# A change to a kernel

A Trainium2 kernel in Tile for eight cores. Each change is traced through the code before it is run; then its result is given, and at the end why.

## The reference

~~~python
import numpy as np
import jax
import jax.numpy as jnp
def _softmax(x, axis=-1):
    return jax.nn.softmax(x, axis=axis)
def _gelu(x):
    return jax.nn.gelu(x, approximate=True)
def _silu(x):
    return jax.nn.silu(x)
def _sigmoid(x):
    return jax.nn.sigmoid(x)
def _layernorm(x, axis=-1, eps=1e-05):
    m = jnp.mean(x, axis=axis, keepdims=True)
    v = jnp.var(x, axis=axis, keepdims=True)
    return (x - m) / jnp.sqrt(v + eps)
def _scatter_add(tgt, idx, src, axis=0):
    return tgt.at[idx].add(src)
def _segment_sum(src, seg, n):
    return jax.ops.segment_sum(src, seg, n)
kernel_name = 'mk_xattn_ffn_d1_seqx_r4_90878f'
def setup_float32(seed: int=0):
    np.random.seed(seed)
    _w = jnp.asarray
    def _rec_inputs():
        import jax
        import jax.numpy as jnp
        _rk = jax.random.key(0)
        x = -0.0002928 + 1 * jax.random.normal(jax.random.fold_in(_rk, 1), (32, 112, 256), jnp.float32)
        _lenS = 112 - jax.random.randint(jax.random.fold_in(_rk, 7), (32,), 0, max(1, 112 // 4) + 1, jnp.int32)
        _lenS2 = 375 - jax.random.randint(jax.random.fold_in(_rk, 8), (32,), 0, max(1, 375 // 4) + 1, jnp.int32)
        _ctx_768P = jax.random.normal(jax.random.fold_in(_rk, 11), (32, 16, 192), jnp.float32)
        _ctx_768c = jax.random.dirichlet(jax.random.fold_in(_rk, 511), 0.3 * jnp.ones((16,), jnp.float32), (32, 375))
        _ctx_768t = jnp.einsum('bsk,bkd->bsd', _ctx_768c, _ctx_768P)
        _ctx_768t = _ctx_768t * jax.lax.rsqrt(jnp.mean(jnp.square(_ctx_768t)) + 1e-12) * 0.953939
        ctx_768 = 2.09791e-05 + 1.00001 * (_ctx_768t + 0.3 * jax.random.normal(jax.random.fold_in(_rk, 611), (32, 375, 192), jnp.float32))
        return (x, ctx_768)
    x, ctx_768 = _rec_inputs()
    def _L0_xattn_setup():
        import jax, jax.numpy as jnp
        import numpy as np
        B, LQ, LKV = (2, 512, 512)
        C, CTX, H, DK = (256, 192, 16, 64)
        SCALE = DK ** (-0.5)
        key = jax.random.key(0)
        kx, ky, kq, kkv, kp, kb = jax.random.split(key, 6)
        return {'x': jax.random.normal(kx, (B, LQ, C), dtype=jnp.float32), 'y': jax.random.normal(ky, (B, LKV, CTX), dtype=jnp.float32), 'Wq': jax.random.normal(kq, (C, H * DK), dtype=jnp.float32) * C ** (-0.5), 'Wkv': jax.random.normal(kkv, (CTX, 2 * H * DK), dtype=jnp.float32) * CTX ** (-0.5), 'Wproj': jax.random.normal(kp, (H * DK, C), dtype=jnp.float32) * (H * DK) ** (-0.5), 'bproj': jax.random.normal(kb, (C,), dtype=jnp.float32) * 0.01}
    _L0_xattn_all = _L0_xattn_setup()
    _L0_xattn_in = {k: v for k, v in _L0_xattn_all.items() if k in ('Wq', 'Wkv', 'Wproj', 'bproj')}
    del _L0_xattn_all
    def _L0_ffn_setup():
        import jax, jax.numpy as jnp
        import numpy as np
        FF_DIM = 512
        TOP_K = 2
        key = jax.random.key(0)
        k1, k2, k3, k4 = jax.random.split(key, 4)
        B, S, D, E, F = (2, 512, 256, 8, FF_DIM)
        std = 0.006
        return {'x': jax.random.normal(k1, (B, S, D), dtype=jnp.float32), 'gate_w': jax.random.normal(k2, (D, E), dtype=jnp.float32) * 0.02, 'gate_up_w': jax.random.normal(k3, (E, D, 2 * F), dtype=jnp.float32) * std, 'down_w': jax.random.normal(k4, (E, F, D), dtype=jnp.float32) * std}
    _L0_ffn_all = _L0_ffn_setup()
    _L0_ffn_in = {k: v for k, v in _L0_ffn_all.items() if k in ('gate_w', 'gate_up_w', 'down_w')}
    del _L0_ffn_all
    return {'x': x, 'ctx_768': ctx_768, 'L0_xattn_Wq': _L0_xattn_in['Wq'], 'L0_xattn_Wkv': _L0_xattn_in['Wkv'], 'L0_xattn_Wproj': _L0_xattn_in['Wproj'], 'L0_xattn_bproj': _L0_xattn_in['bproj'], 'L0_ffn_gate_w': _L0_ffn_in['gate_w'], 'L0_ffn_gate_up_w': _L0_ffn_in['gate_up_w'], 'L0_ffn_down_w': _L0_ffn_in['down_w']}
def reference_float32(x, ctx_768, L0_xattn_Wq, L0_xattn_Wkv, L0_xattn_Wproj, L0_xattn_bproj, L0_ffn_gate_w, L0_ffn_gate_up_w, L0_ffn_down_w):
    import jax
    import jax.numpy as jnp
    def _L0_xattn_ref(x, y, Wq, Wkv, Wproj, bproj):
        import jax, jax.numpy as jnp
        import numpy as np
        B, LQ, LKV = (2, 512, 512)
        C, CTX, H, DK = (256, 192, 16, 64)
        SCALE = DK ** (-0.5)
        b, lq, _ = x.shape
        lkv = y.shape[1]
        q = (x @ Wq).reshape(b, lq, H, DK).transpose(0, 2, 1, 3)
        kv = (y @ Wkv).reshape(b, lkv, 2, H, DK).transpose(2, 0, 3, 1, 4)
        k, v = (kv[0], kv[1])
        atten = jax.nn.softmax(jnp.einsum('bhid,bhjd->bhij', q, k) * SCALE, axis=-1)
        res = jnp.einsum('bhij,bhjd->bhid', atten, v)
        res = res.transpose(0, 2, 1, 3).reshape(b, lq, H * DK)
        out = res @ Wproj + bproj
        return out
    def _L0_ffn_ref(x, gate_w, gate_up_w, down_w):
        import jax, jax.numpy as jnp
        import numpy as np
        FF_DIM = 512
        TOP_K = 2
        B, S, D = x.shape
        E = gate_up_w.shape[0]
        F = down_w.shape[1]
        x_flat = x.reshape(B * S, D)
        router_logits = x_flat @ gate_w
        router_probs = jax.nn.softmax(router_logits, axis=-1)
        top_k_probs, top_k_idx = jax.lax.top_k(router_probs, TOP_K)
        top_k_probs = top_k_probs / jnp.sum(top_k_probs, axis=-1, keepdims=True)
        gate_up = jnp.einsum('nd,edh->enh', x_flat, gate_up_w)
        gate_out = gate_up[..., :F]
        up_out = gate_up[..., F:]
        hidden = jax.nn.silu(gate_out) * up_out
        expert_out = jnp.einsum('enf,efd->end', hidden, down_w)
        out_t = jnp.transpose(expert_out, (1, 0, 2))
        sel = jnp.take_along_axis(out_t, top_k_idx[:, :, None], axis=1)
        output = jnp.sum(sel * top_k_probs[:, :, None], axis=1)
        return output.reshape(B, S, D)
    x = x + _L0_xattn_ref(_layernorm(x, axis=-1), ctx_768, L0_xattn_Wq, L0_xattn_Wkv, L0_xattn_Wproj, L0_xattn_bproj)
    x = x + _L0_ffn_ref(_layernorm(x, axis=-1), L0_ffn_gate_w, L0_ffn_gate_up_w, L0_ffn_down_w)
    return x
_drawn_inputs = setup_float32
def setup_float32(seed=0):
    import zlib
    import numpy as np
    out = dict(_drawn_inputs(seed))
    spreads = {}
    factors = {'L0_xattn_bproj': 6.152,
     'L0_ffn_gate_w': 8.0,
     'L0_ffn_gate_up_w': 8.0,
     'L0_ffn_down_w': 8.0}
    for name, (base, spread) in spreads.items():
        noise = np.random.default_rng([zlib.crc32(name.encode()), seed]).standard_normal(out[name].shape)
        drawn = base * np.exp(spread * noise) if base else spread * noise
        out[name] = jnp.asarray(drawn.astype(out[name].dtype))
    for name, factor in factors.items():
        out[name] = (out[name] * factor).astype(out[name].dtype)
    return out
def setup_inputs():
    return {k: jnp.asarray(v).astype(jnp.bfloat16) for k, v in setup_float32(0).items()}
def reference(**inputs):
    out = reference_float32(**{k: v.astype(jnp.float32) for k, v in inputs.items()})
    return jax.tree.map(lambda v: v.astype(jnp.bfloat16), out)
~~~

## The kernel

This version passes the check below. Lines that stand in the diff are not repeated here, as marked.

~~~python
import concourse.bass as bass
import concourse.tile as tile
from concourse import mybir
from concourse.dve_ops import TENSOR_MUL_SAT
from concourse.masks import make_identity, make_upper_triangular
F32 = mybir.dt.float32
BF = mybir.dt.bfloat16
ALU = mybir.AluOpType
ACT = mybir.ActivationFunctionType
AX = mybir.AxisListType
PSUM = bass.MemoryType.PSUM
EPS = 1e-5
ET = mybir.EngineType
I32 = mybir.dt.int32
F16 = mybir.dt.float16
U32 = mybir.dt.uint32
CAP = 224
BIG = 3.0e38
def input_shard_spec():
    ax = ("core_a", "core_b", "hbm")
    return {"x": (ax, None, None), "ctx_768": (ax, None, None)}
def kernel(tc, ins, outs):
    nc = tc.nc
    x, y = ins["x"], ins["ctx_768"]
    wq, wkv, wpr, bpr = (ins["L0_xattn_" + k] for k in ("Wq", "Wkv", "Wproj", "bproj"))
    wg, wgu, wd = (ins["L0_ffn_" + k] for k in ("gate_w", "gate_up_w", "down_w"))
    out = outs[0]
    NB, Q, D = 4, 112, 256
    T = NB * Q
    with (
        tc.sbuf_pool(name="const", bufs=1) as const,
        tc.sbuf_pool(name="small", bufs=4) as small,
    ):
      with (
        tc.sbuf_pool(name="attn", bufs=1) as attn,
# ... lines 36 to 41 stand in the diff
        yr = y[:, :, :].rearrange("b (p j) c -> p b (j c)", j=3)
        xr = x[:, :, :].rearrange("b q d -> q b d")
        wk_sb = attn.tile([128, 3, 1024], BF, name="wk_sb")
        wv_sb = attn.tile([128, 3, 1024], BF, name="wv_sb")
        wkr = wkv[:, 0:1024].rearrange("(s p) n -> p s n", p=64)
        wvr = wkv[:, 1024:2048].rearrange("(s p) n -> p s n", p=64)
        wq_sb = attn.tile([128, 2, 1024], BF, name="wq_sb")
        wpr_sb = attn.tile([128, 8, D], BF, name="wpr_sb")
        bpr_sb = attn.tile([Q, D], BF, name="bpr_sb")
        wg_sb = const.tile([128, 2, 8], BF, name="wg_sb")
        nc.sync.dma_start(out=y_sb[:, 0:2], in_=yr[:, 0:2])
        nc.scalar.dma_start(out=wk_sb[:64, :, :512], in_=wkr[:, :, :512])
        nc.sync.dma_start(out=wk_sb[64:, :, :512], in_=wkr[:, :, :512])
        nc.scalar.dma_start(out=x_sb[:], in_=xr)
        nc.sync.dma_start(out=wk_sb[:64, :, 512:], in_=wkr[:, :, 512:])
        nc.sync.dma_start(out=wk_sb[64:, :, 512:], in_=wkr[:, :, 512:])
        nc.scalar.dma_start(out=wq_sb[:], in_=wq[:, :].rearrange("(k p) n -> p k n", p=128))
        nc.sync.dma_start(out=wv_sb[:64], in_=wvr)
        nc.sync.dma_start(out=wv_sb[64:], in_=wvr)
        nc.sync.dma_start(out=y_sb[:, 2:4], in_=yr[:, 2:4])
        nc.sync.dma_start(out=bpr_sb[:], in_=bpr[:].unsqueeze(0).broadcast_to([Q, D]))
        nc.sync.dma_start(out=wpr_sb[:], in_=wpr[:, :].rearrange("(k p) n -> p k n", p=128))
        nc.sync.dma_start(out=wg_sb[:], in_=wg[:, :].rearrange("(k p) n -> p k n", p=128))
        wgu_sb, wd_sb = [], []
        for e in range(8):
            a = const.tile([128, 2, 1024], BF, name=f"wgu{e}")
            b = const.tile([128, 4, D], BF, name=f"wd{e}")
            nc.sync.dma_start(out=a[:], in_=wgu[e].rearrange("(k p) n -> p k n", p=128))
# ... lines 70 to 98 stand in the diff
        xT = attn.tile([128, 2, T], BF, name="xT")
        qT = attn.tile([128, 8, T], BF, name="qT")
# ... lines 101 to 116 stand in the diff
            tc.manual_schedule(engines={mybir.EngineType.PE}),
        ):
            def ty(p):
                for s in range(3):
                    ps = at.tile([128, 3, 128], BF, name="ps_at")
# ... lines 122 to 136 stand in the diff
                    for i in range(2):
                        r = slice(64 * i, 64 * i + 64)
                        nc.tensor.matmul(ps[:125, i, :], lhsT=yT[r, p, s, j * 125 : j * 125 + 125], rhs=wv_sb[r, s, hf * 512 : hf * 512 + 512], start=s == 0, stop=s == 2)
                for i, f in ((0, A), (1, V)):
                    f(vv[p][:, i, j, hf * 8 : hf * 8 + 8, :64], ps[:125, i, :].rearrange("p (h d) -> p h d", d=64))
            def s_unit(b, c):
                s = pair.tile([128, 2, 512], F32, name="ps_pair")
                for j in range(3):
                    for i in range(2):
                        r = slice(64 * i, 64 * i + 64)
                        nc.tensor.matmul(s[:, i, j * Q : j * Q + Q], lhsT=kT[b // 2][r, c, b % 2, j * 125 : j * 125 + 128], rhs=qT[r, c, b * Q : b * Q + Q], start=True, stop=True)
                p = pp.tile([125, 2, 336], BF, name="p")
                nc.scalar.activation(p[:], s[:125, :, :336], ACT.Exp, scale=0.125)
                return p[:].rearrange("p i n -> p (i n)")
            def pv_unit(b, g, ps2, o_sb):
                ob = at.tile([128, 4, 65], F32, name="ps_at")
                for cc in range(2):
                    for i in range(2):
                        h = 4 * g + 2 * cc + i
                        for j in range(3):
# ... lines 157 to 165 stand in the diff
                ps = at.tile([128, 8, Q], BF, name="ps_at")
                for c in range(8):
                    nc.tensor.transpose(ps[:, c, :], of[:, c * 128 : c * 128 + 128], ident[:Q, :Q])
                A(oT[b][:], ps[:])
            def post_p(b):
                pr = at.tile([128, D], F32, name="ps_at")
# ... lines 172 to 203 stand in the diff
                nc.scalar.activation(th[:], d12[:], ACT.Tanh, scale=0.5)
                nc.gpsimd.tensor_scalar(w12[:, b, 0:1], th[:], 0.5, 0.5, ALU.mult, ALU.add)
                nc.gpsimd.tensor_scalar(w12[:, b, 1:2], th[:], -0.5, 0.5, ALU.mult, ALU.add)
# ... lines 207 to 283 stand in the diff
                        for f in range(4):
                            nc.tensor.matmul(ps[:, d, :CAP].shape_from_register(rp_[e]), lhsT=wd_sb[e][:, f, d * 128 : d * 128 + 128], rhs=h[e][:, f, :CAP].shape_from_register(rp_[e]), start=f == 0, stop=f == 3)
                    ys = yss[e % 2]
# ... lines 287 to 302 stand in the diff
                        nc.tensor.transpose(pt_ps[:Q, st, t, :], pw[:, t, st * Q : st * Q + Q], ident[:Q, :Q])
                pt = pts[g]
                V(pt, pt_ps[:Q])
                down(7)
                yield
                y_ps = at.tile([128, 4, D], BF, name="ps_at")
                for st in range(4):
                    for d in range(2):
                        nc.tensor.transpose(y_ps[:Q, st, d * 128 : d * 128 + 128], yT[:, d, st * Q : st * Q + Q], ident[:])
                y2 = y2s[g]
                A(y2[:, 0:2], y_ps[:Q, 0:2])
                V(y2[:, 2:4], y_ps[:Q, 2:4])
                yield
                rs = late.tile([Q, 2, D], BF, name=f"res{g}")
                for t in range(2):
                    cps = at.tile([128, D], F32, name="ps_at")
                    for st in range(4):
                        nc.tensor.matmul(cps[:Q], lhsT=pt[:, st, t, :], rhs=y2[:, st, :], start=st == 0, stop=st == 3)
                    nc.vector.tensor_tensor(rs[:, t, :], cps[:Q], x1[:, b0 + t, :], ALU.add)
                res.append(rs)
            oT, xt2, res = {}, {}, []
# ... lines 324 to 358 stand in the diff
            v0 = [lambda j=j, hf=hf: v_unit(0, j, hf) for hf in range(2) for j in range(3)]
            v1 = [lambda j=j, hf=hf: v_unit(1, j, hf) for hf in range(2) for j in range(3)]
            def pv(b, g):
                if g == 0:
                    osb[b] = work.tile([Q, 16, 64], BF, name="o_sb")
                pv_unit(b, g, [P[b, 2 * g], P[b, 2 * g + 1]], osb[b])
            def phase(b, units, early):
                n = len(units)
                done = 0
                for c in range(8):
                    P[b, c] = s_unit(b, c)
                    while done < min(n, ((c + 1) * n + 7) // 8):
                        units[done]()
                        done += 1
                    for f in early.get(c, []):
                        f()
            L = lambda f, *a: lambda: f(*a)
            phase(0, v0 + k1[:3], {})
            phase(1, k1[3:], {1: [L(pv, 0, 0)], 3: [L(pv, 0, 1)], 5: [L(pv, 0, 2)], 7: [L(pv, 0, 3)]})
            phase(2, v1[:3], {1: [L(pv, 1, 0), L(post_t, 0)], 3: [L(pv, 1, 1), L(post_p, 0)], 5: [L(pv, 1, 2)], 6: [L(post_x, 0)], 7: [L(pv, 1, 3), L(post_r, 0)]})
            phase(3, v1[3:], {0: [L(post_t, 1)], 1: [L(pv, 2, 0), L(post_p, 1)], 3: [L(pv, 2, 1), L(post_x, 1)], 4: [L(post_r, 1)], 5: [L(pv, 2, 2)], 6: [], 7: [L(pv, 2, 3)]})
            r0 = route(0)
            post_t(2)
            pv(3, 0)
            post_p(2)
            pv(3, 1)
            G = moe(0, *r0)
            step = lambda n=1: [next(G, None) for _ in range(n)]
            step(1)
            pv(3, 2)
            step(1)
            pv(3, 3)
            post_x(2)
            step(1)
            post_t(3)
            post_r(2)
            step(1)
            post_p(3)
            step(5)
            post_x(3)
            step(1)
            post_r(3)
            step(4)
            r1 = route(1)
            step(20)
            for _ in moe(1, *r1):
                pass
        for g in range(2):
            every = evs[g]
            with tc.collective(replica_groups=[list(range(8))], shared_outs=[every], sems=1) as cc:
                (recv,) = cc.sems
                cc.remote_dma_broadcast_einops(every, res[g][:], remote_sem=recv, repeat="R p b f -> S p R b f")
                cc.wait_inc(recv, 16, acquire=[every])
            for b, eng in ((0, nc.sync), (1, nc.scalar)):
                eng.dma_start(out=out[:, :, :].rearrange("(r g b) q d -> g b q r d", r=8, g=2)[g, b], in_=every[:, :, b, :])
~~~

## The check

Each version is built for the chip and then run in the instruction-level simulator with its race detector on. The run must end, and the outputs must be finite and agree with the reference within bounds. A version can fail by a data race, a semaphore race, a deadlock, NaN or inf, wrong values, a read of memory that it has not written, or a refusal by the build. The simulator fills memory that was never written with NaN and refuses most reads of bytes that still belong to an earlier tile. Tile gives a tile its slot at its first write; tiles of one tag take their slots in the order in which the code first writes them, while other ready work may be reordered; a deadlock over slots is found when the kernel is built.

## Change 1, to the kernel above

~~~diff
--- before.py
+++ after.py
@@ -36,6 +36,7 @@
         tc.sbuf_pool(name="work", bufs=3) as work,
         tc.sbuf_pool(name="pp", bufs=17) as pp,
         tc.sbuf_pool(name="late", bufs=1) as late,
+        tc.sbuf_pool(name="mo", bufs=1) as mo,
       ):
         x_sb = attn.tile([Q, NB, D], BF, name="x_sb")
         y_sb = attn.tile([125, NB, 576], BF, name="y_sb")
@@ -70,29 +71,28 @@
             nc.sync.dma_start(out=b[:], in_=wd[e].rearrange("(k p) n -> p k n", p=128))
             wgu_sb.append(a)
             wd_sb.append(b)
+        tri = const.tile([Q, Q], BF, name="tri")
+        ones = const.tile([Q, Q], BF, name="ones")
+        iof = attn.tile([Q, 448], F32, name="iof")
+        io448 = const.tile([Q, 448], F16, name="io448")
+        io8 = const.tile([Q, 8], F32, name="io8")
+        warm = attn.tile([128, 512], BF, name="warm")
+        nc.vector.memset(warm[:], 0.0)
         ident = const.tile([128, 128], BF, name="ident")
         make_identity(nc, ident[:])
-        mhalf = const.tile([Q, 1], F32, name="mhalf")
+        mhalf = const.tile([Q, NB], F32, name="mhalf")
         nc.gpsimd.memset(mhalf[:], -0.5)
-        tri = const.tile([Q, Q], BF, name="tri")
-        make_upper_triangular(nc, tri[:], 1.0, diag=False)
-        ones = const.tile([Q, Q], BF, name="ones")
-        nc.gpsimd.memset(ones[:], 1.0)
-        iof = const.tile([Q, 448], F32, name="iof")
-        nc.gpsimd.iota(iof[:], pattern=[[1, 448]], base=0, channel_multiplier=0, allow_small_or_imprecise_dtypes=True)
-        io448 = const.tile([Q, 448], F16, name="io448")
-        nc.gpsimd.tensor_copy(io448[:], iof[:])
-        io1 = const.tile([Q, CAP], BF, name="io1")
-        nc.gpsimd.tensor_scalar_add(io1[:], iof[:, :CAP], 1.0)
         V, A = nc.vector.tensor_copy, nc.scalar.copy
+        def rstd(dst, var):
+            nc.gpsimd.tensor_scalar_add(dst, var, EPS)
+            nc.gpsimd.tensor_tensor(dst, dst, mhalf[:, : dst.shape[1]], ALU.pow)
         def layernorm(src, dst):
             st = small.tile([Q, 6], F32, name="st")
             nc.vector.bn_stats(out=st[:], in_=src)
             mv = small.tile([Q, 2], F32, name="mv")
             nc.vector.bn_aggr(out=mv[:], in_=st[:])
             rs = small.tile([Q, 1], F32, name="rs")
-            nc.gpsimd.tensor_scalar_add(mv[:, 1:2], mv[:, 1:2], EPS)
-            nc.gpsimd.tensor_tensor(rs[:], mv[:, 1:2], mhalf[:], ALU.pow)
+            rstd(rs[:], mv[:, 1:2])
             nc.vector.tensor_scalar(dst, src, mv[:, 0:1], rs[:], ALU.subtract, ALU.mult)
         yT = attn.tile([128, 2, 3, 375], BF, name="yT")
         xb = const.tile([Q, NB, D], F32, name="xb")
@@ -101,16 +101,14 @@
         kT = [attn.tile([128, 8, 2, 384], BF, name=f"kT{p}") for p in range(2)]
         vv = [attn.tile([125, 2, 3, 16, 65], BF, name=f"vv{p}") for p in range(2)]
         x1 = const.tile([Q, NB, D], F32, name="x1")
-        xnk = const.tile([128, NB, D], BF, name="xnk")
-        nc.gpsimd.memset(xnk[96:128], 0.0)
-        pd = const.tile([128, 2, 8, CAP], BF, name="pd")
-        nc.gpsimd.memset(pd[96:128], 0.0)
-        sc = const.tile([Q, NB, 16], BF, name="sc")
-        oh = const.tile([Q, NB, 2, 8], F32, name="oh")
+        xnk = const.tile([Q, NB, D], BF, name="xnk")
+        sc = const.tile([Q, NB, 2, 8], BF, name="sc")
+        rall = const.tile([Q, NB, 16], F32, name="rall")
+        oh = const.tile([Q, NB, 2, 2, 8], BF, name="oh")
         w12 = const.tile([Q, NB, 2], F32, name="w12")
         for p in range(2):
-            nc.gpsimd.memset(kT[p][:, :, :, 375:384], 0.0)
-            nc.gpsimd.memset(vv[p][:, :, :, :, 64:65], 1.0)
+            nc.vector.memset(kT[p][:, :, :, 375:384], 0.0)
+            nc.vector.memset(vv[p][:, :, :, :, 64:65], 1.0)
         with (
             tc.tile_pool(name="pair", bufs=3, space=PSUM) as pair,
             tc.tile_pool(name="at", bufs=2, space=PSUM) as at,
@@ -122,15 +120,18 @@
                     for j in range(3):
                         for i in range(2):
                             nc.tensor.transpose(ps[64 * i : 64 * i + 64, j, :125], y_sb[:, 2 * p + i, j * 192 + s * 64 : j * 192 + s * 64 + 64], ident[:125, :125])
-                    V(yT[:, p, s, :].rearrange("p (j n) -> p j n", j=3), ps[:, :, :125])
+                    (A if s == 1 else V)(yT[:, p, s, :].rearrange("p (j n) -> p j n", j=3), ps[:, :, :125])
             def k_unit(p, c):
                 ps = pair.tile([128, 2, 512], F32, name="ps_pair")
                 for s in range(3):
                     for i in range(2):
                         r = slice(64 * i, 64 * i + 64)
                         nc.tensor.matmul(ps[:, i, :375], lhsT=wk_sb[r, s, c * 128 : c * 128 + 128], rhs=yT[r, p, s, :], start=s == 0, stop=s == 2)
-                A(kT[p][:, c, 0, :375], ps[:, 0, :375])
-                V(kT[p][:, c, 1, :375], ps[:, 1, :375])
+                if p == 0:
+                    A(kT[p][:, c, 0, :375], ps[:, 0, :375])
+                    V(kT[p][:, c, 1, :375], ps[:, 1, :375])
+                else:
+                    V(kT[p][:, c, :, :375], ps[:, :, :375])
             def v_unit(p, j, hf):
                 ps = pair.tile([128, 2, 512], F32, name="ps_pair")
                 for s in range(3):
@@ -157,9 +158,9 @@
                             o0 = i * 336 + j * Q
                             m = min(128, 672 - o0)
                             nc.tensor.matmul(ob[:m, 2 * cc + i, :], lhsT=ps2[cc][:, o0 : o0 + m], rhs=vv[b // 2][:, b % 2, j, h, :], start=j == 0, stop=j == 2)
-                rl = small.tile([Q, 4, 1], F32, name="rl")
-                nc.vector.reciprocal(rl[:], ob[:Q, :, 64:65])
-                nc.vector.tensor_tensor(o_sb[:, 4 * g : 4 * g + 4, :], ob[:Q, :, :64], rl[:].broadcast_to([Q, 4, 64]), ALU.mult)
+                rl = rall[:, b, 4 * g : 4 * g + 4].unsqueeze(2)
+                nc.vector.reciprocal(rl, ob[:Q, :, 64:65])
+                nc.vector.tensor_tensor(o_sb[:, 4 * g : 4 * g + 4, :], ob[:Q, :, :64], rl.broadcast_to([Q, 4, 64]), ALU.mult)
             def post_t(b):
                 of = osb[b][:].rearrange("q h d -> q (h d)")
                 oT[b] = work.tile([128, 8, Q], BF, name="oT")
@@ -172,32 +173,26 @@
                 for c in range(8):
                     nc.tensor.matmul(pr[:Q], lhsT=oT[b][:, c, :], rhs=wpr_sb[:, c, :], start=c == 0, stop=c == 7)
                 nc.vector.tensor_tensor(x1[:, b, :], pr[:Q], xb[:, b, :], ALU.add)
-                layernorm(x1[:, b, :], xnk[:Q, b, :])
+                layernorm(x1[:, b, :], xnk[:, b, :])
             def post_x(b):
                 ps = at.tile([128, 2, Q], BF, name="ps_at")
                 for k in range(2):
-                    nc.tensor.transpose(ps[:, k, :], xnk[:Q, b, k * 128 : k * 128 + 128], ident[:Q, :Q])
+                    nc.tensor.transpose(ps[:, k, :], xnk[:, b, k * 128 : k * 128 + 128], ident[:Q, :Q])
                 xt2[b] = work.tile([128, 2, Q], BF, name="xt2")
                 V(xt2[b][:], ps[:])
             def post_r(b):
                 lg = at.tile([128, 8], F32, name="ps_at")
                 for k in range(2):
                     nc.tensor.matmul(lg[:Q], lhsT=xt2[b][:, k, :], rhs=wg_sb[:, k, :], start=k == 0, stop=k == 1)
-                ls = small.tile([Q, 8], F32, name="ls")
-                V(ls[:], lg[:Q])
                 m8 = small.tile([Q, 8], F32, name="m8")
-                nc.vector.max(m8[:], ls[:])
+                nc.vector.max(m8[:], lg[:Q])
                 ix = small.tile([Q, 8], U32, name="ix")
-                nc.vector.max_index(ix[:], m8[:], ls[:])
-                ixf = small.tile([Q, 2], F32, name="ixf")
-                V(ixf[:], ix[:, 0:2])
-                i8 = iof[:, 0:8]
-                gt = small.tile([Q, 8], F32, name="gt")
-                for k in range(2):
-                    nc.vector.tensor_scalar(oh[:, b, k, :], i8, ixf[:, k : k + 1], None, ALU.is_equal)
-                nc.vector.tensor_scalar(gt[:], i8, ixf[:, 0:1], None, ALU.is_gt)
-                nc.vector.tensor_tensor(sc[:, b, 0:8], oh[:, b, 0, :], oh[:, b, 1, :], ALU.add)
-                nc.vector.scalar_tensor_tensor(sc[:, b, 8:16], i8, ixf[:, 1:2], gt[:], ALU.is_gt, ALU.add)
+                nc.vector.max_index(ix[:], m8[:], lg[:Q])
+                ixb = ix[:, 0:2].unsqueeze(2).broadcast_to([Q, 2, 8])
+                i8 = io8[:].unsqueeze(1).broadcast_to([Q, 2, 8])
+                nc.vector.tensor_tensor(oh[:, b, 0], i8, ixb, ALU.is_equal)
+                nc.vector.tensor_tensor(oh[:, b, 1], i8, ixb, ALU.is_gt)
+                nc.vector.tensor_tensor(sc[:, b], oh[:, b, :, 0, :], oh[:, b, :, 1, :], ALU.add)
                 d12 = small.tile([Q, 1], F32, name="d12")
                 nc.vector.tensor_tensor(d12[:], m8[:, 0:1], m8[:, 1:2], ALU.subtract)
                 th = small.tile([Q, 1], F32, name="th")
@@ -207,77 +202,74 @@
             def route(g):
                 b0, b1 = 2 * g, 2 * g + 1
                 rp = at.tile([128, 3, 16], F32, name="ps_at")
-                mm = lambda o, l, r, st, sp_: nc.tensor.matmul(o, lhsT=l[:], rhs=r, start=st, stop=sp_)
-                sl, cu = slice(0, 8), slice(8, 16)
-                mm(rp[:Q, 2, :], ones, sc[:, b0, :], True, False)
-                mm(rp[:Q, 2, :], ones, sc[:, b1, :], False, True)
-                mm(rp[:Q, 0, sl], tri, sc[:, b0, sl], True, True)
-                mm(rp[:Q, 1, sl], tri, sc[:, b1, sl], True, False)
-                mm(rp[:Q, 1, sl], ones, sc[:, b0, sl], False, True)
-                mm(rp[:Q, 0, cu], tri, sc[:, b0, sl], True, False)
-                mm(rp[:Q, 0, cu], ones, sc[:, b0, cu], False, False)
-                mm(rp[:Q, 0, cu], ones, sc[:, b1, cu], False, True)
-                mm(rp[:Q, 1, cu], tri, sc[:, b1, sl], True, False)
-                mm(rp[:Q, 1, cu], ones, sc[:, b0, sl], False, False)
-                mm(rp[:Q, 1, cu], ones, sc[:, b0, cu], False, False)
-                mm(rp[:Q, 1, cu], ones, sc[:, b1, cu], False, True)
+                f16 = lambda b: sc[:, b].rearrange("q a e -> q (a e)")
+                def mm(o, *ops):
+                    for i, (l, r) in enumerate(ops):
+                        nc.tensor.matmul(o, lhsT=l[:], rhs=r, start=i == 0, stop=i == len(ops) - 1)
+                mm(rp[:Q, 0, 8:16], (tri, sc[:, b0, 0]), (ones, sc[:, b0, 1]), (ones, sc[:, b1, 1]))
+                mm(rp[:Q, 1, 8:16], (tri, sc[:, b1, 0]), (ones, sc[:, b0, 0]), (ones, sc[:, b0, 1]), (ones, sc[:, b1, 1]))
+                mm(rp[:Q, 2, :], (ones, f16(b0)), (ones, f16(b1)))
+                po = small.tile([Q, 2, 2, 8], F32, name="po")
+                for k in range(2):
+                    nc.vector.tensor_tensor(po[:, :, k, :], rp[:Q, 0:2, 8:16], oh[:, b0 : b0 + 2, 0, k, :], ALU.mult)
+                ps = small.tile([Q, 2, 2], F32, name="pos")
+                nc.vector.tensor_reduce(ps[:], po[:], AX.X, ALU.add)
+                pw, pu = pws[g], pus[g]
+                for t in range(2):
+                    pa, pb = pabs[t]
+                    for k, p in ((0, pa), (1, pb)):
+                        nc.vector.tensor_scalar(p, io448[:], ps[:, t, k : k + 1], None, ALU.is_equal)
+                    nc.vector.tensor_tensor(pu[:, t, :], pa, pb, ALU.add)
                 cn = small.tile([1, 16], I32, name="cn")
                 nc.vector.tensor_scalar_max(cn[:, 0:8], rp[0:1, 2, 0:8], 1.0)
                 V(cn[:, 8:16], rp[0:1, 2, 8:16])
-                rk = small.tile([Q, 2, 8], F32, name="rk")
-                nc.vector.scalar_tensor_tensor(rk[:], rp[:Q, 0:2, 0:8], 1.0, sc[:, b0 : b0 + 2, 0:8], ALU.add, ALU.mult)
-                po = small.tile([Q, 2, 2, 8], F32, name="po")
-                for k in range(2):
-                    nc.vector.tensor_tensor(po[:, :, k, :], rp[:Q, 0:2, 8:16], oh[:, b0 : b0 + 2, k, :], ALU.mult)
-                ps = small.tile([Q, 2, 2], F32, name="pos")
-                nc.vector.tensor_reduce(ps[:], po[:], AX.X, ALU.add)
-                for e in range(8):
-                    for t in range(2):
-                        nc.vector.tensor_scalar(pd[:Q, t, e, :], io1[:], rk[:, t, e : e + 1], None, ALU.is_equal)
-                pw = pws[g]
                 for t in range(2):
                     pa, pb = pabs[t]
-                    for k, p in ((0, pa), (1, pb)):
-                        nc.vector.tensor_scalar(p, io448[:], ps[:, t, k : k + 1], w12[:, b0 + t, k : k + 1], ALU.is_equal, ALU.mult)
-                    nc.vector.tensor_tensor(pw[:, t, :], pa, pb, ALU.add)
-                return cn, pw
-            def moe(g, cn, pw):
+                    nc.gpsimd.tensor_scalar(pa, pa, w12[:, b0 + t, 0:1], None, ALU.mult)
+                    nc.gpsimd.tensor_scalar(pb, pb, w12[:, b0 + t, 1:2], None, ALU.mult)
+                    nc.gpsimd.tensor_tensor(pw[:, t, :], pa, pb, ALU.add)
+                return cn, pw, pu
+            def moe(g, cn, pw, pu):
                 b0 = 2 * g
+                _, off = nc.values_load_multi_w_load_instructions(cn[0:1, 8:16], engines=[ET.Pool, ET.DVE], min_val=0, max_val=448, skip_runtime_bounds_check_because="counts of the tokens of one group")
                 _, nn = nc.values_load_multi_w_load_instructions(cn[0:1, 0:8], engines=[ET.PE, ET.Activation, ET.DVE], min_val=1, max_val=CAP, skip_runtime_bounds_check_because="counts of the tokens of one group")
-                _, off = nc.values_load_multi_w_load_instructions(cn[0:1, 8:16], engines=[ET.Pool, ET.DVE], min_val=0, max_val=448, skip_runtime_bounds_check_because="counts of the tokens of one group")
-                rp_, ra, rv = [], [], []
+                rp_, ra, rv, ra4, rv4 = [], [], [], [], []
                 for e in range(8):
                     i = 8 * g + e
                     rp_.append(nc.tensor.shape_register(i))
                     ra.append(nc.scalar.shape_register(i))
-                    rv.append(nc.vector.shape_register(i))
+                    ra4.append(nc.scalar.shape_register(16 + i))
+                    rv4.append(nc.vector.shape_register(i))
                 xg, h = {}, {}
-                yT = yTs[g]
+                yT, xp = yTs[g], xps[g]
+                dp = pair.tile([128, 2, 512], F32, name="ps_pair")
+                for d in range(2):
+                    for t in range(2):
+                        nc.tensor.matmul(dp[:, d, :448], lhsT=xnk[:, b0 + t, d * 128 : d * 128 + 128], rhs=pu[:, t, :], start=t == 0, stop=t == 1)
+                V(xp[:, 0, :448], dp[:, 0, :448])
+                A(xp[:, 1, :448], dp[:, 1, :448])
                 def disp(e):
                     n = nn[e]
                     nc.tensor.move_shape([rp_[e]], [[(1, n)]])
-                    nc.vector.move_shape([rv[e]], [[(1, n), (256, 2)]])
+                    nc.vector.move_shape([rv4[e]], [[(1, n), (256, 4)]])
                     nc.scalar.move_shape([ra[e]], [[(1, n), (256, 2)]])
-                    ps = at.tile([128, 2, 256], F32, name="ps_at")
-                    for d in range(2):
-                        for t in range(2):
-                            nc.tensor.matmul(ps[:, d, :CAP].shape_from_register(rp_[e]), lhsT=xnk[:, b0 + t, d * 128 : d * 128 + 128], rhs=pd[:, t, e, :].shape_from_register(rp_[e]), start=t == 0, stop=t == 1)
-                    xg[e] = xgs[e % 2]
-                    nc.vector.tensor_copy(xg[e][:, :, :CAP].shape_from_register(rv[e]), ps[:, :, :CAP].shape_from_register(rv[e]))
-                def gu(e, hf):
-                    if hf == 0:
+                    nc.scalar.move_shape([ra4[e]], [[(1, n), (256, 4)]])
+                    xg[e] = xgs[e % 3]
+                    V(xg[e][:, :, :CAP], xp[:, :, bass.ds(off[e], CAP)])
+                def gu(e, a):
+                    if a == 0:
                         h[e] = hs[e % 2]
                     ps = pair.tile([128, 2, 512], F32, name="ps_pair")
-                    pv4 = ps[:].rearrange("p a (f n) -> p a f n", f=2)
-                    for a in range(2):
-                        for fi in range(2):
-                            f = 2 * hf + fi
-                            for k in range(2):
-                                c0 = a * 512 + f * 128
-                                nc.tensor.matmul(pv4[:, a, fi, :CAP].shape_from_register(rp_[e]), lhsT=wgu_sb[e][:, k, c0 : c0 + 128], rhs=xg[e][:, k, :CAP].shape_from_register(rp_[e]), start=k == 0, stop=k == 1)
-                    sg = sgs[(2 * e + hf) % 3]
-                    nc.scalar.activation(sg[:, :, :CAP].shape_from_register(ra[e]), pv4[:, 0, :, :CAP].shape_from_register(ra[e]), ACT.Silu)
-                    nc.vector.custom_op(TENSOR_MUL_SAT, out=h[e][:, 2 * hf : 2 * hf + 2, :CAP].shape_from_register(rv[e]), in0=pv4[:, 1, :, :CAP].shape_from_register(rv[e]), in1=sg[:, :, :CAP].shape_from_register(rv[e]), s0=BIG, s1=-BIG)
+                    pv4 = ps[:].rearrange("p a (f n) -> p (a f) n", f=2)
+                    for f in range(4):
+                        for k in range(2):
+                            c0 = a * 512 + f * 128
+                            nc.tensor.matmul(pv4[:, f, :CAP].shape_from_register(rp_[e]), lhsT=wgu_sb[e][:, k, c0 : c0 + 128], rhs=xg[e][:, k, :CAP].shape_from_register(rp_[e]), start=k == 0, stop=k == 1)
+                    sg = sgs[e % 2]
+                    if a == 0:
+                        nc.scalar.activation(sg[:, :, :CAP].shape_from_register(ra4[e]), pv4[:, :, :CAP].shape_from_register(ra4[e]), ACT.Silu)
+                    else:
+                        nc.vector.custom_op(TENSOR_MUL_SAT, out=h[e][:, :, :CAP].shape_from_register(rv4[e]), in0=pv4[:, :, :CAP].shape_from_register(rv4[e]), in1=sg[:, :, :CAP].shape_from_register(rv4[e]), s0=BIG, s1=-BIG)
                 def down(e):
                     ps = at.tile([128, 2, 256], F32, name="ps_at")
                     for d in range(2):
@@ -287,16 +279,17 @@
                     nc.scalar.activation(ys[:, :, :CAP].shape_from_register(ra[e]), ps[:, :, :CAP].shape_from_register(ra[e]), ACT.Copy)
                     (nc.vector if e == 7 else nc.gpsimd).tensor_copy(yT[:, :, bass.ds(off[e], CAP)], ys[:, :, :CAP])
                 disp(0)
+                disp(1)
                 yield
                 for e in range(8):
-                    if e < 7:
-                        disp(e + 1)
+                    if e < 6:
+                        disp(e + 2)
                     gu(e, 0)
+                    gu(e, 1)
                     yield
-                    gu(e, 1)
                     if e > 0:
                         down(e - 1)
-                    yield
+                        yield
                 pt_ps = at.tile([128, 4, 2, Q], BF, name="ps_at")
                 for t in range(2):
                     for st in range(4):
@@ -324,35 +317,62 @@
             k0 = kT[0][:].rearrange("p c i n -> p (c i n)")
             v0f = vv[0][:Q].rearrange("p a b c d -> p (a b c d)")
             hs = [k0[:, 1024 * i : 1024 * i + 1024].rearrange("p (f n) -> p f n", n=256) for i in range(2)]
-            xgs = [k0[:, 2048 + 512 * i : 2560 + 512 * i].rearrange("p (f n) -> p f n", n=256) for i in range(2)]
-            sgs = [k0[:, 3072 + 512 * i : 3584 + 512 * i].rearrange("p (f n) -> p f n", n=256) for i in range(3)]
-            yTs = [k0[:, 4608:5952].rearrange("p (d n) -> p d n", d=2), wq_sb[:].rearrange("p k n -> p (k n)")[:, :1344].rearrange("p (d n) -> p d n", d=2)]
+            sgs = [k0[:, 2048 + 1024 * i : 3072 + 1024 * i].rearrange("p (f n) -> p f n", n=256) for i in range(2)]
+            wkf = wk_sb[:].rearrange("p s n -> p (s n)")
+            xgs = [wkf[:, 512 * i : 512 * i + 512].rearrange("p (f n) -> p f n", n=256) for i in range(3)]
+            xps = [wkf[:, 1536:2880].rearrange("p (d n) -> p d n", d=2)] * 2
+            yTs = [k0[:, 4096:5440].rearrange("p (d n) -> p d n", d=2), wq_sb[:].rearrange("p k n -> p (k n)")[:, :1344].rearrange("p (d n) -> p d n", d=2)]
             yss = [yT[:].rearrange("p a b n -> p (a b n)")[:, 512 * i : 512 * i + 512].rearrange("p (f n) -> p f n", n=256) for i in range(2)]
             pts = [v0f[:, 896 * i : 896 * i + 896].rearrange("p (s t q) -> p s t q", t=2, q=Q) for i in range(2)]
             pws = [v0f[:, 1792 + 896 * i : 2688 + 896 * i].rearrange("p (t n) -> p t n", t=2) for i in range(2)]
             y2s = [v0f[:, 3584 + 1024 * i : 4608 + 1024 * i].rearrange("p (s d) -> p s d", d=D) for i in range(2)]
-            wkf = wk_sb[:Q].rearrange("p s n -> p (s n)")
-            pabs = [[wkf[:, 448 * (2 * t + k) : 448 * (2 * t + k) + 448] for k in range(2)] for t in range(2)]
+            pus = [y_sb[:Q].rearrange("p b n -> p (b n)")[:, 896 * i : 896 * i + 896].rearrange("p (t n) -> p t n", t=2) for i in range(2)]
+            pabs = [[mo.tile([Q, 448], BF, name=f"pab{t}{k}")[:] for k in range(2)] for t in range(2)]
             evs = [kT[1][:Q].rearrange("p c i n -> p (c i n)"), vv[1][:Q].rearrange("p a b c d -> p (a b c d)")]
             evs = [v[:, :4096].rearrange("p (r b f) -> p r b f", r=8, b=2) for v in evs]
+            def const_setup():
+                nc.vector.memset(xps[0][:, :, 448:], 0.0)
+                make_upper_triangular(nc, tri[:], 1.0, diag=False)
+                nc.gpsimd.memset(ones[:], 1.0)
+                nc.gpsimd.iota(iof[:], pattern=[[1, 448]], base=0, channel_multiplier=0, allow_small_or_imprecise_dtypes=True)
+                nc.gpsimd.tensor_copy(io448[:], iof[:])
+                nc.gpsimd.tensor_copy(io8[:], iof[:, 0:8])
+            wps = at.tile([128, 512], F32, name="ps_at")
+            for _ in range(9):
+                nc.tensor.matmul(wps[:], lhsT=warm[:, :128], rhs=warm[:], start=True, stop=True)
             ty(0)
+            st4 = attn.tile([Q, NB, 6], F32, name="st4")
+            mv4 = attn.tile([Q, NB, 2], F32, name="mv4")
+            rs4 = attn.tile([Q, NB], F32, name="rs4")
+            xn4 = attn.tile([Q, NB, D], BF, name="xn4")
             for b in range(NB):
-                xn = work.tile([Q, D], BF, name="xn")
-                layernorm(x_sb[:, b, :], xn[:])
-                ps = at.tile([128, 2, Q], BF, name="ps_at")
+                nc.vector.bn_stats(out=st4[:, b, :], in_=x_sb[:, b, :])
+            for b in range(NB):
+                nc.vector.bn_aggr(out=mv4[:, b, :], in_=st4[:, b, :])
+            rstd(rs4[:], mv4[:, :, 1])
+            for b in range(NB):
+                nc.vector.tensor_scalar(xn4[:, b, :], x_sb[:, b, :], mv4[:, b, 0:1], rs4[:, b : b + 1], ALU.subtract, ALU.mult)
+            for c in range(6):
+                k_unit(0, c)
+            ps = at.tile([128, 2, NB, Q], BF, name="ps_at")
+            for b in range(NB):
                 for k in range(2):
-                    nc.tensor.transpose(ps[:, k, :], xn[:, k * 128 : k * 128 + 128], ident[:Q, :Q])
-                V(xT[:, :, b * Q : b * Q + Q], ps[:])
-                nc.gpsimd.tensor_tensor(xb[:, b, :], x_sb[:, b, :], bpr_sb[:], ALU.add)
-            for c in range(8):
+                    nc.tensor.transpose(ps[:, k, b, :], xn4[:, b, k * 128 : k * 128 + 128], ident[:Q, :Q])
+            for k, f in ((0, V), (1, A)):
+                f(xT[:, k, :], ps[:, k].rearrange("p b q -> p (b q)"))
+            for c in range(6, 8):
                 k_unit(0, c)
             for c in range(0, 8, 2):
                 ps = pair.tile([128, 2, 512], F32, name="ps_pair")
                 for i in range(2):
                     for k in range(2):
                         nc.tensor.matmul(ps[:, i, :T], lhsT=wq_sb[:, k, (c + i) * 128 : (c + i) * 128 + 128], rhs=xT[:, k, :], start=k == 0, stop=k == 1)
-                (A if c % 4 else V)(qT[:, c : c + 2, :], ps[:, :, :T])
+                for i, f in ((0, A), (1, V)):
+                    f(qT[:, c + i, :], ps[:, i, :T])
             ty(1)
+            for b in range(NB):
+                nc.gpsimd.tensor_tensor(xb[:, b, :], x_sb[:, b, :], bpr_sb[:], ALU.add)
+            const_setup()
             P = {}
             osb = {}
             k1 = [lambda c=c: k_unit(1, c) for c in range(8)]
~~~

### Trace

1. The hunks, in diff order.
- Pools: a new SBUF pool `mo`, bufs 1.
- Constants: `tri`, `ones`, `iof`, `io448`, `io8` are only declared here and their fills move into `const_setup`. `warm` is new, `mhalf` becomes [Q, 4], `io1` goes, `rstd` is split out.
- Buffers: `pd` goes, `xnk` becomes [Q, ...], `sc` and `oh` change shape, `rall` is new, and the `kT`/`vv` memsets move to Vector.
- Units: `ty` and `k_unit` change copy engines; `pv_unit` keeps its reciprocal in `rall`.
- `post_r`, `route`: logits are read straight from PSUM, `pu` is new, fewer matmuls.
- `moe`: one dispatch per group into `xp`, then slices at `off[e]`; `gu` is split by gate and up; registers 16 to 31 are used.
- Aliases: `xgs` and `xps` move into `wk_sb`, `pus` into `y_sb`, `sgs` and `yTs` shift in `kT[0]`.
- Prologue: warm-up matmuls, batched layernorm, reordered `k_unit(0, c)`, then `const_setup()` after `ty(1)`.

2. Space. Added per partition: `mo` 4 x 896 = 3584, `xn4` 2048, `warm` 1024, `rall` 256, and a few hundred bytes. Removed: `pd` 2 x 8 x 224 x 2 = 7168, `io1` 448, three `xn` slots 1536, `ls` and others. The net is a reduction, so growth is no issue.

3. Constants moved late. Are `tri`, `ones`, `io448`, `io8` read before `const_setup`? Their readers are `post_r` (first in phase 2) and `route(0)`; both are traced after `const_setup()`. `mhalf` and `ident` are still filled before `rstd(rs4[:], ...)` and `ty(0)`. `warm` is memset before the nine matmuls. `rstd` on `mv4[:, :, 1]` has shape [112, 4] against `mhalf[:, :4]`. This closes.

4. PSUM. `ps_pair` takes two banks in three slots, and `ps_at` one bank in two slots, so eight. The new transpose tile `[128, 2, NB, Q]` BF is 1792 bytes, inside one bank. In `route`, each `mm` group opens and finishes before the next opens, over disjoint columns of one bank. A later `start` clears bits but not data, as the Trainium skill's PSUM page states, so finished sums remain. The `gu` tile holds f = 0,1 in bank 0 and f = 2,3 in bank 1, and each f finishes its two k before the next starts. This closes.

5. Operand legality. `nc.vector.max(m8[:], lg[:Q])` and `max_index` have one tensor input from PSUM. The `po` product reads `rp` in PSUM and `oh` in SBUF. The `TENSOR_MUL_SAT` call takes `pv4` from PSUM and `sg` from SBUF. The PSUM page allows one PSUM tensor input. The new GpSimd work in `route` touches `pa`, `pb`, `pw`, `w12`, all SBUF. Whether registers 16 to 31 exist is not shown.

6. Dispatch arithmetic. `xp` has 672 columns per d: 448 written from `dp`, and 448 to 671 must be finite, because `bass.ds(off[e], CAP)` reaches 448 + 224 = 672. The writer of the tail is `nc.vector.memset(xps[0][:, :, 448:], 0.0)` in `const_setup`. So who else uses those bytes at that time?

7. `wkf` flattens `wk_sb` [128, 3, 1024], and `xps` is `wkf[:, 1536:2880]` split into two rows of 672. The memset therefore covers flat columns 1536 + 448 = 1984 up to 2208, and 1536 + 672 + 448 = 2656 up to 2880, on all 128 partitions. In `wk_sb` terms:
- s = 1, columns 960 to 1023;
- s = 2, columns 0 to 159;
- s = 2, columns 608 to 831.

8. Are the key weights finished with by then? `k_unit(0, c)` for c = 0..7 is traced earlier. But `k1 = [lambda c=c: k_unit(1, c) for c in range(8)]` follows `const_setup()`, and its calls come in `phase(0, v0 + k1[:3], {})` and `phase(1, k1[3:], ...)`. Each runs `lhsT=wk_sb[r, s, c * 128 : c * 128 + 128]` for s = 0, 1, 2. First trip c = 0: columns 0 to 127, with s = 2 wholly zero. c = 1: columns 128 to 159 are zero at s = 2. Middle trip c = 5: columns 640 to 767, s = 2 wholly zero; c = 4 and c = 6 are partly zero. Last trip c = 7: columns 960 to 1023 are zero at s = 1.

9. Could the order rescue it? Tile takes dependences from traced accesses: the memset must follow the `k_unit(0, c)` reads, and the `k_unit(1, c)` reads must follow the memset. No reload of `wk_sb` is printed after it; its DMAs come at the head. So every schedule hands zeros to `k_unit(1, c)`. There is no race and no NaN, only wrong finite numbers.

10. Size of the error. For batches 2 and 3, 64 + 160 + 224 = 448 of 1024 key columns lose one third of their 192-term contraction. That touches heads 0, 1, half of 2, half of 9, 10, 11, 12 and 15. Logits have a spread near one, so they shift by several tenths in those heads. The attention mix then moves by roughly a tenth, and this enters `x1` directly. The router then sees different logits, so some tokens in group 1 swap experts. This applies on each of eight cores to half the tokens, far above bf16 rounding.

11. Other aliases. `pus` ends at 1792 of 2304 columns of `y_sb`, whose last reader is `ty(1)`, earlier. `xgs` occupies `wkf[:, :1536]`, written only in `moe`, after the `k1` calls. `yTs[0]` ends at 5440 of 6144 in `kT[0]`; `hs` and `sgs` end at 4096. `xps` is shared by both groups, and `dp` rewrites only `:448`, so the tail stays zero. These close.

12. Slots and ends. `moe` now yields fewer times, but `step` uses `next(G, None)`, so `step(20)` drains it harmlessly. Three `xgs` serve a lookahead of two: `disp(e + 2)` takes slot (e + 2) % 3, last read by `gu(e - 1, ...)`, traced earlier. `down(7)` precedes the final transposes. No cycle appears in the traced order.

13. Weighing. The certain fault is the early zeroing of `wk_sb` by `const_setup`, ahead of all eight `k_unit(1, c)`. It is ordered and finite, so no race or uninitialised-read complaint should come first. The unseen register limit is only a possibility. The forecast is a run that ends with finite outputs that miss the reference on batches 2 and 3 of each core.

Verdict before the run: it gives wrong values (chance of passing: 4 in 100).

### Result

The version gave wrong values.

~~~text
AssertionError: relative error 6.035425e-02 > 2e-2
assert 0.06035425442739007 < 0.02
~~~

## Trying a fix

Steps 7 to 9 found this fault. The message's 6.035425e-02 against 2e-2 is a finite value error, as the zeroed `wk_sb` columns would give. The repair keeps the tail zeroed for `disp`, but only after the last `k_unit(1, c)` in `phase(1, k1[3:], ...)`.

~~~diff
--- before.py
+++ after.py
@@ -332,5 +332,4 @@
             evs = [v[:, :4096].rearrange("p (r b f) -> p r b f", r=8, b=2) for v in evs]
             def const_setup():
-                nc.vector.memset(xps[0][:, :, 448:], 0.0)
                 make_upper_triangular(nc, tri[:], 1.0, diag=False)
                 nc.gpsimd.memset(ones[:], 1.0)
@@ -398,4 +397,5 @@
             phase(2, v1[:3], {1: [L(pv, 1, 0), L(post_t, 0)], 3: [L(pv, 1, 1), L(post_p, 0)], 5: [L(pv, 1, 2)], 6: [L(post_x, 0)], 7: [L(pv, 1, 3), L(post_r, 0)]})
             phase(3, v1[3:], {0: [L(post_t, 1)], 1: [L(pv, 2, 0), L(post_p, 1)], 3: [L(pv, 2, 1), L(post_x, 1)], 4: [L(post_r, 1)], 5: [L(pv, 2, 2)], 6: [], 7: [L(pv, 2, 3)]})
+            nc.vector.memset(xps[0][:, :, 448:], 0.0)
             r0 = route(0)
             post_t(2)
~~~

All eight `k_unit(1, c)` now read the loaded weights, since the memset is traced after phase 3. It still precedes `moe(0, *r0)`, whose first `disp` reads up to column 672, and both groups rewrite only `:448`. Space and PSUM use do not change. The remaining risk is a second numeric fault in `route` or `moe` hidden under the first error; their counts and aliases close on rereading, so a pass is likely. Chance of passing: 90 in 100.

The patched version passed the check.

The run confirms the patched version in the build and the simulator; it was not run on a chip. The patch cures the fault and keeps every part of the change; the memset only leaves `const_setup()` for a later place. One reading in the forecast is false: "whose first `disp` reads up to column 672". `off[0]` is 0, so `disp(0)` reads columns 0 to 223; later ones can reach 671. By the code, dropping the memset is another mend.

## Why change 1 failed

The rule comes from the code: a view may overwrite bytes of its tile only after the last traced read that needs their old contents under the other name. Before the change, `wk_sb` was reused only by `pabs`, written in `route`, after both phases that call `k_unit(1, c)`. The change gave the tile a write in `const_setup()`, ahead of them. A chip would multiply by the same zeros, so it would be harmed too (not run).

The trace in hindsight. Steps 7 to 9 decided it: the flat ranges recount correctly, `k1` follows `const_setup()`, and the order holds in every schedule. Step 6 is incomplete in "The writer of the tail is `nc.vector.memset(xps[0][:, :, 448:], 0.0)`": the DMAs into `wk_sb` write those bytes first. By the code the tail is finite without the memset, `gu` reads only `n` columns of `xg`, and the final transposes read only columns 0 to 447 of `yT`. Step 10's sizes ("several tenths", "roughly a tenth") were estimates; the message gives one overall error. The pass of the patched version settles step 5's doubt over shape registers 16 to 31 for the build and the simulator, and shows that the remaining aliases and slots of steps 11 and 12 meet the check. No second fault showed.

To carry over. When a buffer is made a view of a weight tile, list the traced reads of that weight still to come and place every write of the view, an initialising one too, after the last of them that reads the same bytes; check also whether the old bytes are already finite and reach no result, so that no initialisation is needed.
